# Attention phase rescheduled: score maxima turned and kept one unit ahead, output projection moved to even units, with the waits on their shared PSUM banks regrouped

A Trainium2 kernel in raw Bass, reviewed for correctness before it was run.

## The reference

~~~python
import numpy as np
import jax
import jax.numpy as jnp
def _softmax(x, axis=-1):
    return jax.nn.softmax(x, axis=axis)
def _gelu(x):
    return jax.nn.gelu(x, approximate=True)
def _silu(x):
    return jax.nn.silu(x)
def _sigmoid(x):
    return jax.nn.sigmoid(x)
def _layernorm(x, axis=-1, eps=1e-05):
    m = jnp.mean(x, axis=axis, keepdims=True)
    v = jnp.var(x, axis=axis, keepdims=True)
    return (x - m) / jnp.sqrt(v + eps)
def _scatter_add(tgt, idx, src, axis=0):
    return tgt.at[idx].add(src)
def _segment_sum(src, seg, n):
    return jax.ops.segment_sum(src, seg, n)
kernel_name = 'mk_xattn_ffn_d1_seqx_r4_e16a37'
def setup_inputs(seed: int=0):
    np.random.seed(seed)
    _w = jnp.asarray
    def _rec_inputs():
        import jax
        import jax.numpy as jnp
        _rk = jax.random.key(seed)
        x = -0.0002928 + 1 * jax.random.normal(jax.random.fold_in(_rk, 1), (128, 128, 256), jnp.float32)
        _lenS = 128 - jax.random.randint(jax.random.fold_in(_rk, 7), (128,), 0, max(1, 128 // 4) + 1, jnp.int32)
        _lenS2 = 128 - jax.random.randint(jax.random.fold_in(_rk, 8), (128,), 0, max(1, 128 // 4) + 1, jnp.int32)
        _ctx_1024P = jax.random.normal(jax.random.fold_in(_rk, 11), (128, 16, 256), jnp.float32)
        _ctx_1024c = jax.random.dirichlet(jax.random.fold_in(_rk, 511), 0.3 * jnp.ones((16,), jnp.float32), (128, 128))
        _ctx_1024t = jnp.einsum('bsk,bkd->bsd', _ctx_1024c, _ctx_1024P)
        _ctx_1024t = _ctx_1024t * jax.lax.rsqrt(jnp.mean(jnp.square(_ctx_1024t)) + 1e-12) * 0.953939
        ctx_1024 = -1.39393e-06 + 0.999914 * (_ctx_1024t + 0.3 * jax.random.normal(jax.random.fold_in(_rk, 611), (128, 128, 256), jnp.float32))
        return (x, ctx_1024)
    x, ctx_1024 = _rec_inputs()
    def _L0_xattn_setup():
        import jax, jax.numpy as jnp
        import numpy as np
        B, T, D, H = (2, 512, 256, 16)
        DH = D // H
        key = jax.random.key(seed)
        ks = jax.random.split(key, 11)
        s = 1.0 / np.sqrt(D)
        return {'q': jax.random.normal(ks[0], (B, T, D), jnp.float32), 'k': jax.random.normal(ks[1], (B, T, D), jnp.float32), 'v': jax.random.normal(ks[2], (B, T, D), jnp.float32), 'wq_w': jax.random.normal(ks[3], (D, D), jnp.float32) * s, 'wq_b': jnp.zeros((D,), jnp.float32), 'wk_w': jax.random.normal(ks[4], (D, D), jnp.float32) * s, 'wk_b': jnp.zeros((D,), jnp.float32), 'wv_w': jax.random.normal(ks[5], (D, D), jnp.float32) * s, 'wv_b': jnp.zeros((D,), jnp.float32), 'wo_w': jax.random.normal(ks[6], (D, D), jnp.float32) * s, 'wo_b': jnp.zeros((D,), jnp.float32)}
    _L0_xattn_all = _L0_xattn_setup()
    _L0_xattn_in = {k: v for k, v in _L0_xattn_all.items() if k in ('wq_w', 'wq_b', 'wk_w', 'wk_b', 'wv_w', 'wv_b', 'wo_w', 'wo_b')}
    del _L0_xattn_all
    def _L0_ffn_setup():
        import jax, jax.numpy as jnp
        import numpy as np
        B, T, D, E, H = (8, 512, 256, 8, 64)
        LN_EPS = 1e-05
        key = jax.random.key(seed)
        ks = jax.random.split(key, 4)
        return {'x': jax.random.normal(ks[0], (B, T, D), dtype=jnp.float32), 'Wg': jax.random.normal(ks[1], (E, D), dtype=jnp.float32) * 0.02, 'ln_scale': jnp.ones((E, D), dtype=jnp.float32), 'ln_bias': jnp.zeros((E, D), dtype=jnp.float32), 'W1': jax.random.normal(ks[2], (E, D, H), dtype=jnp.float32) * 0.02, 'b1': jnp.zeros((E, H), dtype=jnp.float32), 'W2': jax.random.normal(ks[3], (E, H, D), dtype=jnp.float32) * 0.02, 'b2': jnp.zeros((E, D), dtype=jnp.float32)}
    _L0_ffn_all = _L0_ffn_setup()
    _L0_ffn_in = {k: v for k, v in _L0_ffn_all.items() if k in ('Wg', 'ln_scale', 'ln_bias', 'W1', 'b1', 'W2', 'b2')}
    del _L0_ffn_all
    return {'x': x, 'ctx_1024': ctx_1024, 'L0_xattn_wq_w': _L0_xattn_in['wq_w'], 'L0_xattn_wq_b': _L0_xattn_in['wq_b'], 'L0_xattn_wk_w': _L0_xattn_in['wk_w'], 'L0_xattn_wk_b': _L0_xattn_in['wk_b'], 'L0_xattn_wv_w': _L0_xattn_in['wv_w'], 'L0_xattn_wv_b': _L0_xattn_in['wv_b'], 'L0_xattn_wo_w': _L0_xattn_in['wo_w'], 'L0_xattn_wo_b': _L0_xattn_in['wo_b'], 'L0_ffn_Wg': _L0_ffn_in['Wg'], 'L0_ffn_ln_scale': _L0_ffn_in['ln_scale'], 'L0_ffn_ln_bias': _L0_ffn_in['ln_bias'], 'L0_ffn_W1': _L0_ffn_in['W1'], 'L0_ffn_b1': _L0_ffn_in['b1'], 'L0_ffn_W2': _L0_ffn_in['W2'], 'L0_ffn_b2': _L0_ffn_in['b2']}
def reference(x, ctx_1024, L0_xattn_wq_w, L0_xattn_wq_b, L0_xattn_wk_w, L0_xattn_wk_b, L0_xattn_wv_w, L0_xattn_wv_b, L0_xattn_wo_w, L0_xattn_wo_b, L0_ffn_Wg, L0_ffn_ln_scale, L0_ffn_ln_bias, L0_ffn_W1, L0_ffn_b1, L0_ffn_W2, L0_ffn_b2):
    import jax
    import jax.numpy as jnp
    def _L0_xattn_ref(q, k, v, wq_w, wq_b, wk_w, wk_b, wv_w, wv_b, wo_w, wo_b):
        import jax, jax.numpy as jnp
        import numpy as np
        B, T, D, H = (2, 512, 256, 16)
        DH = D // H
        b, t, d = q.shape
        wq = (q @ wq_w.T + wq_b).reshape(b, t, H, DH)
        wk = (k @ wk_w.T + wk_b).reshape(b, t, H, DH)
        wv = (v @ wv_w.T + wv_b).reshape(b, t, H, DH)
        scores = jnp.einsum('bthd,bshd->bhts', wq, wk) / jnp.sqrt(jnp.float32(DH))
        probs = jax.nn.softmax(scores, axis=-1)
        attn = jnp.einsum('bhts,bshd->bthd', probs, wv)
        attn = attn.reshape(b, t, d)
        return attn @ wo_w.T + wo_b
    def _L0_ffn_ref(x, Wg, ln_scale, ln_bias, W1, b1, W2, b2):
        import jax, jax.numpy as jnp
        import numpy as np
        B, T, D, E, H = (8, 512, 256, 8, 64)
        LN_EPS = 1e-05
        Bs, Ts, Ds = x.shape
        xt = x.reshape(Bs * Ts, Ds)
        logits = xt @ Wg.T
        top1 = jnp.argmax(logits, axis=-1)
        mu = jnp.mean(xt, axis=-1, keepdims=True)
        var = jnp.mean(jnp.square(xt - mu), axis=-1, keepdims=True)
        xhat = (xt - mu) * jax.lax.rsqrt(var + LN_EPS)
        n_experts = Wg.shape[0]
        def body(y, p):
            s_e, b_e, w1, bb1, w2, bb2, eid = p
            h = jax.nn.gelu((xhat * s_e + b_e) @ w1 + bb1, approximate=False)
            out = h @ w2 + bb2
            mask = (top1 == eid)[:, None].astype(out.dtype)
            return (y + mask * out, None)
        y0 = jnp.zeros_like(xt)
        y, _ = jax.lax.scan(body, y0, (ln_scale, ln_bias, W1, b1, W2, b2, jnp.arange(n_experts)))
        return y.reshape(Bs, Ts, Ds)
    x = x + _L0_xattn_ref(_layernorm(x, axis=-1), ctx_1024, ctx_1024, L0_xattn_wq_w, L0_xattn_wq_b, L0_xattn_wk_w, L0_xattn_wk_b, L0_xattn_wv_w, L0_xattn_wv_b, L0_xattn_wo_w, L0_xattn_wo_b)
    x = x + _L0_ffn_ref(_layernorm(x, axis=-1), L0_ffn_Wg, L0_ffn_ln_scale, L0_ffn_ln_bias, L0_ffn_W1, L0_ffn_b1, L0_ffn_W2, L0_ffn_b2)
    return x
_drawn_inputs = setup_inputs
def setup_inputs(seed=0):
    import zlib
    import numpy as np
    out = dict(_drawn_inputs(seed))
    spreads = {'L0_xattn_wq_b': (0.0, 0.327),
     'L0_xattn_wk_b': (0.0, 2.0),
     'L0_xattn_wv_b': (0.0, 0.1),
     'L0_xattn_wo_b': (0.0, 0.1),
     'L0_ffn_ln_scale': (1.0, 0.6),
     'L0_ffn_ln_bias': (0.0, 2.0),
     'L0_ffn_b1': (0.0, 0.8),
     'L0_ffn_b2': (0.0, 0.1)}
    factors = {}
    for name, (base, spread) in spreads.items():
        noise = np.random.default_rng([zlib.crc32(name.encode()), seed]).standard_normal(out[name].shape)
        drawn = base * np.exp(spread * noise) if base else spread * noise
        out[name] = jnp.asarray(drawn.astype(out[name].dtype))
    for name, factor in factors.items():
        out[name] = (out[name] * factor).astype(out[name].dtype)
    return out
~~~

## The kernel before

This version passed the check below.

Parts that the change does not touch are left out, as marked.

~~~python
from contextlib import ExitStack
import concourse.bass as bass
from concourse import mybir
F32 = mybir.dt.float32
F32R = mybir.dt.float32r
BF16 = mybir.dt.bfloat16
ALU = mybir.AluOpType
ACT = mybir.ActivationFunctionType
AX_X = mybir.AxisListType.X
P = 128
EPS = 1e-5
FAR = -float(2**30)
def at(pair, per_group, group, k):
    return pair * (2 * per_group) + (group * per_group + k)
def wait(engine, semaphore, value):
    if not isinstance(value, int) or value > 0:
        engine.wait_ge(semaphore, value)
def index(engine, value):
    return value if isinstance(value, int) else engine.snap(value)
def in_register(engine, value):
    return value if isinstance(value, int) else engine.to_reg(value)
def xattn_moe(nc, x, ctx_in, wq, bq, wk, bk, wv, bv, wo, bo, wg, ln_s, ln_b, w1, b1, w2, b2, out):
    BATCH, T, D = x.shape
    E, _, HID = w1.shape
    DH = 16
    H = D // DH
    C = D // P
    HC = H // C
    GB = 4
    GT = GB * T
    GROUPS = BATCH // GB
    PAIRS = GROUPS // 2
    UNITS = GB * C
    MC = E * HID // P
    EC = P // HID
    assert T == P and D == 256 and GROUPS % 2 == 0 and PAIRS > 2 and GROUPS * GB == BATCH
    Q_PARTS = (0, 0, 0, 1, 1, 2)
    K_PARTS = (0, 1, 2, 0, 1, 0)
    NPROD = len(Q_PARTS)
    KP = NPROD * DH
    PACK = 16 * NPROD
    EP = 32
    HP = 2 * DH
    ITEMS = 10
# ... lines 45 to 47 left out
    parts_dram = [[nc.dram_tensor(f"{z}_parts_scratch{n}", [3, D, GT], BF16, kind="Internal").ap()
                   for n in range(2)] for z in "qk"]
    x2_dram = nc.dram_tensor("x2_scratch", [BATCH, T, D], F32, kind="Internal").ap()
    x2_v = x2_dram.rearrange("(g b) t d -> g t b d", b=GB)
    with ExitStack() as stack:
        def sb(name, shape, dt=F32):
            return stack.enter_context(nc.sbuf_tensor(name, shape, dt))
        def sem(name):
            return stack.enter_context(nc.semaphore(name))
# ... lines 57 to 103 left out
        SPLIT = ((0, 0), (0, 1), (1, 0))
# ... lines 105 to 117 left out
        def psum(name, shape, dt=F32):
            return stack.enter_context(nc.psum_tensor(name, shape, dt))
# ... lines 120 to 137 left out
        s_bn, s_mv, s_ve, s_rstd, s_xn, s_xb = (sem(n) for n in (
            "bn_stats_done", "mean_var_done", "var_eps_done", "rstd_done", "xn_done", "xb_done"))
        s_tl = sem("transposed_lo_done")
        s_pp, s_pe = sem("projection_in_psum"), sem("projection_kept")
        s_r, s_mid, s_lo = sem("remainder_done"), sem("mid_done"), sem("lo_done")
        s_s, s_red, s_hi, s_mp, s_mt, s_mte, s_st, s_exp, s_pv, s_rc, s_nrm = (sem(n) for n in (
            "scores_ready", "max_done", "max_hi_done", "max_parts_done", "max_transposed", "max_kept",
            "scoresT_ready", "exp_done", "pv_ready", "recip_done", "attn_normed"))
        s_uv, s_tpv = sem("pvT_kept"), sem("pv_transposed")
        s_at, s_ath, s_ate = sem("attn_transposed"), sem("attnT_hi_done"), sem("attnT_kept")
        s_y, s_x2 = sem("wo_ready"), sem("x2_done")
        CONSTS = 3 + E + 1 + 2 + 2 + 7
        SETUP_DVE = C + 8 + 4
        SLICES = [((1, 4), (1, 5)), ((1, 6), (1, 7)), (), ((1, 8),), (), ((1, 9),), ((2, 0), (2, 1)), ((2, 2), (2, 3))]
        MIDS = {0: 0, 1: 1}
# ... lines 153 to 157 left out
        FIRST, LAST = 0, PAIRS - 1
        def pairs(engine, group_step):
            for n in range(2):
                group_step(FIRST, n, True, False)
            with engine.Fori(FIRST + 1, LAST) as pair:
                for n in range(2):
                    group_step(pair, n, False, False)
            for n in range(2):
                group_step(LAST, n, False, True)
        f_ld = [sem(f"ffn_x2_loaded{n}") for n in range(2)]
        f_st = [sem(f"ffn_out_stored{n}") for n in range(2)]
# ... lines 169 to 176 left out
        GK = 5
# ... lines 178 to 183 left out
        def ffn_sync(sp):
# ... lines 185 to 194 left out
            load(0, 1)
            def group(pair, n, is_first, is_last):
                if not is_last:
                    load(pair, n + 2)
                store(pair, n)
# ... lines 200 to 202 left out
        def ffn_pool(pool):
# ... lines 204 to 226 left out
            lo_of_xT(0, 0)
            def group(pair, n, is_first, is_last):
                more = not (is_last and n == 1)
                if not is_last:
                    norm(pair, n + 2)
                if more:
                    lo_of_xT(pair, n + 1)
            pairs(pool, group)
        def ffn_act(act):
# ... lines 236 to 252 left out
            for c in range(C):
                keep_xT(0, 0, c)
            def group(pair, n, is_first, is_last):
                keep_onehot(pair, n)
                for m in range(MC):
                    gelu(pair, n, m)
                    if m == 1 and not (is_last and n == 1):
                        copy(pair, n + 1)
                if not (is_last and n == 1):
                    for c in range(C):
                        keep_xT(pair, n + 1, c)
            pairs(act, group)
        def ffn_dve(dve):
# ... lines 266 to 324 left out
            keep_logits(0, 0)
            def group(pair, n, is_first, is_last):
                more = not (is_last and n == 1)
                route(pair, n)
                if more:
                    normalise(pair, n + 1)
                for m in range(MC):
                    split_hidden(pair, n, m)
                if not is_last:
                    stats_of(pair, n + 2)
                add(pair, n, 0)
                if more:
                    split_xT(pair, n + 1)
                add(pair, n, 1)
                if more:
                    keep_logits(pair, n + 1)
                add(pair, n, 2)
                add(pair, n, 3)
            pairs(dve, group)
        def ffn_pe(pe):
# ... lines 345 to 400 left out
            turn_logits(0, 0)
            def group(pair, n, is_first, is_last):
                more = not (is_last and n == 1)
                hidden(pair, n, 0)
                turn_onehot(pair, n)
# ... lines 406 to 408 left out
                for m in range(2, MC):
                    hidden(pair, n, m)
                    mask(pair, n, m)
                if more:
                    for c in range(C):
                        turn(pair, n + 1, c)
                for b in range(GB):
                    output(pair, n, b)
                    if b == 1 and more:
                        gate(pair, n + 1)
                if more:
                    turn_logits(pair, n + 1)
            pairs(pe, group)
        block = stack.enter_context(nc.Block())
        @block.sync
        def _(sp):
# ... lines 425 to 428 left out
            def load_c(pair, g):
                src = c_v[index(sp, pair * 2 + g)]
                wait(sp, s_pp, at(pair, ITEMS, g - 1, 2))
                sp.dma_start(cin[:], src).then_inc(ld_c, 16)
            def store_x2(pair, g):
# ... lines 434 to 436 left out
            def store_parts(pair, g, z):
                wait(sp, s_lo, at(pair, 2, g, z + 1))
                there = parts_dram[z][g % 2]
                sp.dma_start(there.rearrange("n (c p) t -> p n c t", p=P), parts[z][:]).then_inc(st_parts[z], 16)
            def pack(pair, g, z):
                there = parts_dram[z][g % 2]
                wait(sp, st_parts[z], at(pair, 16, g, 16))
                for n, part in enumerate((Q_PARTS, K_PARTS)[z]):
                    sp.dma_start(packed[z][g % 2][n * DH:(n + 1) * DH, :, :],
                                 there[part].rearrange("(h d) t -> d h t", d=DH)).then_inc(pk[z][g % 2], 16)
            for n, v in enumerate((bq, bk, bv)):
                sp.dma_start(rows[n * C:(n + 1) * C, :], v.rearrange("(c p) -> c p", p=P)).then_inc(s_small, 16)
# ... lines 449 to 466 left out
            for z in range(2):
                store_parts(0, 0, z)
                pack(0, 0, z)
            def group(pair, g, is_first, is_last):
                more = not (is_last and g == 1)
                if not is_last:
                    load_x(pair, g + 2)
                    load_c(pair, g + 2)
                if more:
                    for z in range(2):
                        store_parts(pair, g + 1, z)
                        pack(pair, g + 1, z)
                if not (is_first and g == 0):
                    store_x2(pair, g - 1)
            pairs(sp, group)
            store_x2(LAST, 1)
            for n in range(2):
                sp.wait_ge(st_x2[n], 16 * PAIRS)
            ffn_sync(sp)
        @block.gpsimd
        def _(pool):
# ... lines 488 to 514 left out
            def lo_of_k(pair, n):
                pool.wait_ge(s_mid, at(pair, 2, n, 2))
                g.tensor_tensor(parts[1][:, 2, :, :], z32[1][:], parts[1][:, 1, :, :], ALU.subtract).then_inc(s_lo, 1)
            def residual(pair, n):
                pool.wait_ge(s_xn, at(pair, GB, n, GB))
                wait(pool, st_x2[n % 2], (pair + n // 2) * 16)
# ... lines 521 to 524 left out
            pool.wait_ge(s_set, SETUP_DVE)
            residual(0, 0)
            norm(0, 1)
            lo_of_k(0, 0)
            def group(pair, n, is_first, is_last):
                if not (is_last and n == 1):
                    lo_of_k(pair, n + 1)
                if not is_last:
                    norm(pair, n + 2)
                if not (is_last and n == 1):
                    residual(pair, n + 1)
            pairs(pool, group)
            ffn_pool(pool)
        @block.scalar
        def _(act):
            a = nc.scalar
            def keep_max(pair, n, u):
                act.wait_ge(s_mt, at(pair, UNITS, n, u + 1))
                a.copy(negmaxT[u % 2][0:2 * HC, :], maxT_ps).then_inc(s_mte, 1)
            def keep_pvT(pair, n, b):
                act.wait_ge(s_pv, at(pair, UNITS, n, C * (b + 1)))
                wait(act, s_tpv, at(pair, GB, n, b))
                a.copy(uvT[:], pv_ps[:]).then_inc(s_uv, 1)
            def item(pair, n, k):
                act.wait_ge(s_pp, at(pair, ITEMS, n, k + 1))
                ps = pp_ps[k % 2]
                if k < 4:
                    last = a.copy((cT, xT)[k // 2][0][:, k % 2, :].bitcast(F32R), ps[:])
                elif k < 8:
                    z, m = (k - 4) // 2, k % 2
                    if m == 0:
                        wait(act, s_lo, at(pair, 2, n - 1, z + 1))
                        wait(act, st_parts[z], at(pair, 16, n - 1, 16))
                    bias = cols[:, z * C + m:z * C + m + 1]
                    a.activation(z32[z][:, m, :], ps[:], ACT.Identity, bias=bias)
                    last = a.activation(parts[z][:, 0, m, :], ps[:], ACT.Identity, bias=bias)
                else:
                    b = 2 * (k - 8)
                    last = a.copy(v1[n % 2][:, b:b + 2, :, 0:DH],
                                  ps[:].rearrange("p (b h d) -> p b h d", b=2, d=DH))
                last.then_inc(s_pe, 1)
            def mid(pair, n, z):
                act.wait_ge(s_r, at(pair, 2, n, z + 1))
                a.copy(parts[z][:, 1, :, :], z32[z][:]).then_inc(s_mid, 1)
            def exp(pair, n, u):
                act.wait_ge(s_st, at(pair, UNITS, n, u + 1))
                wait(act, s_pv, at(pair, UNITS, n, u - 1))
                a.activation(pT[u % 2][:], st_ps[:], ACT.Exp, scale=DH ** -0.5).then_inc(s_exp, 1)
            def items(pair, n, u, is_last):
                for ahead, k in SLICES[u]:
                    if not is_last or n + ahead < 2:
                        item(pair, n + ahead, k)
            for k, (dst, width) in enumerate(weight_banks):
                act.wait_ge(s_wt, k + 1)
                a.copy(dst, pp_ps[k % 2][0:P, 0:width]).then_inc(s_wtc, 1)
            act.wait_ge(s_set, SETUP_DVE)
            for k in range(ITEMS):
                item(0, 0, k)
                if k == 8:
                    mid(0, 0, 0)
            mid(0, 0, 1)
            for k in range(4):
                item(0, 1, k)
            def group(pair, n, is_first, is_last):
                more = not (is_last and n == 1)
                for u in range(UNITS):
                    keep_max(pair, n, u)
                    if u % 2 == 1:
                        if u > 1:
                            keep_pvT(pair, n, u // 2 - 1)
                        elif not (is_first and n == 0):
                            keep_pvT(pair, n - 1, GB - 1)
                    if u > 1:
                        exp(pair, n, u)
                    items(pair, n, u, is_last)
                    if u <= 1:
                        exp(pair, n, u)
                    if more and u in MIDS:
                        mid(pair, n + 1, MIDS[u])
            pairs(act, group)
            keep_pvT(LAST, 1, GB - 1)
            ffn_act(act)
        @block.vector
        def _(dve):
            v = nc.vector
            step = [0]
            def setup(ins):
                step[0] += 1
                ins.then_inc(s_set, 1)
                dve.wait_ge(s_set, step[0])
            def stats_of(pair, n):
                dve.wait_ge(ld_x[n % 2], (pair + n // 2 + 1) * 16)
                for b in range(GB):
                    v.bn_stats(stats[:, b, :], xin[n % 2][:, b, :]).then_inc(s_bn, 1)
                for b in range(GB):
                    count = in_register(dve, at(pair, GB, n, b + 1))
                    dve.wait_ge(s_const, 1)
                    dve.wait_ge(s_bn, count)
                    v.bn_aggr(mv[:, b, :], stats[:, b, :]).then_inc(s_mv, 1)
            def normalise(pair, n):
                dve.wait_ge(s_rstd, at(pair, 1, n, 1))
                wait(dve, s_pp, at(pair, ITEMS, n - 1, 4))
                for b in range(GB):
                    v.tensor_scalar(xn[:, b, :], xin[n % 2][:, b, :], mv[:, b, 0:1], rstd[:, b:b + 1],
                                    ALU.subtract, ALU.mult).then_inc(s_xn, 1)
            def remainder(pair, n, z):
                dve.wait_ge(s_pe, at(pair, ITEMS, n, 6 + 2 * z))
                v.tensor_tensor(z32[z][:], z32[z][:], parts[z][:, 0, :, :], ALU.subtract).then_inc(s_r, 1)
            def lo(pair, n, z):
                dve.wait_ge(s_mid, at(pair, 2, n, z + 1))
                v.tensor_tensor(parts[z][:, 2, :, :], z32[z][:], parts[z][:, 1, :, :],
                                ALU.subtract).then_inc(s_lo, 1)
            def maxima(pair, n, u):
                dve.wait_ge(s_s, at(pair, UNITS, n, u + 1))
                v.tensor_reduce(negmax[u % 2][:], s_ps[:].rearrange("p (h s) -> p h s", s=P), AX_X, ALU.max,
                                negate=True).then_inc(s_red, 1)
                dve.wait_ge(s_red, at(pair, UNITS, n, u + 1))
                wait(dve, s_mt, at(pair, UNITS, n, u - 1))
                v.tensor_copy(negmax_p[u % 2][:, 0:HC], negmax[u % 2][:]).then_inc(s_hi, 1)
                dve.wait_ge(s_hi, at(pair, UNITS, n, u + 1))
                v.tensor_tensor(negmax_p[u % 2][:, HC:2 * HC], negmax[u % 2][:], negmax_p[u % 2][:, 0:HC],
                                ALU.subtract).then_inc(s_mp, 1)
# ... lines 647 to 653 left out
            def keep_attn(pair, n, b):
# ... lines 655 to 657 left out
                from_ps = attnT_ps.rearrange("p (c t) -> p c t", c=C)
                v.tensor_copy(hi[:].bitcast(F32R), from_ps).then_inc(s_ath, 1)
                dve.wait_ge(s_ath, at(pair, GB, n, b + 1))
                v.tensor_tensor(lo[:].bitcast(F32R), from_ps, hi[:], ALU.subtract).then_inc(s_ate, 1)
            def lower(pair, n, k):
                hi, lo = (cT, xT)[k // 2]
                dve.wait_ge(s_pe, at(pair, ITEMS, n, k + 1))
                v.tensor_tensor(lo[:, k % 2, :].bitcast(F32R), pp_ps[k % 2][:], hi[:, k % 2, :],
                                ALU.subtract).then_inc(s_tl, 1)
            def residual(pair, n, b):
                dve.wait_ge(s_y, at(pair, GB, n, b + 1))
                if b == 0:
# ... lines 670 to 680 left out
                dve.wait_ge(s_wtc, k + 1)
                v.tensor_tensor(w[1][:].rearrange("p c d -> p (c d)").bitcast(F32R), pp_ps[k % 2][:],
                                w[0][:].rearrange("p c d -> p (c d)"), ALU.subtract).then_inc(s_wl, 1)
            stats_of(0, 0)
            dve.wait_ge(s_wt, len(weight_banks) + 1)
            dve.wait_ge(s_wtc, len(weight_banks))
            for m in range(MC):
                for e in range(EC):
                    r = slice(e * HID, (e + 1) * HID)
                    v.tensor_tensor(c1[r, m:m + 1], pp_ps[0][r, EC * m + e:EC * m + e + 1],
                                    cols[r, 3 * C + m:3 * C + m + 1], ALU.add)
            for c in range(C):
                ls = ecols[:, c, E:2 * E].unsqueeze(2).broadcast_to([P, E, HID])
                setup(v.tensor_tensor(w1s[:, c, :, :], w1s[:, c, :, :], ls, ALU.mult))
            for full, upper, rest in ((w1s.rearrange("p c e h -> p (c e h)"), w1_hi[:].rearrange("p c e h -> p (c e h)"),
                                  w1_lo[:].rearrange("p c e h -> p (c e h)")),
                                 (w2s.rearrange("p m d -> p (m d)"), w2_hi[:].rearrange("p m d -> p (m d)"),
                                  w2_lo[:].rearrange("p m d -> p (m d)"))):
                setup(v.tensor_copy(upper.bitcast(F32R), full))
                setup(v.tensor_tensor(rest.bitcast(F32R), full, upper, ALU.subtract))
            setup(v.memset(wg_pad[:].rearrange("p c e -> p (c e)"), 0.0))
            setup(v.tensor_copy(wg_pad[:, :, 0:E], ecols[:, :, 0:E]))
            setup(v.tensor_copy(b2p[:], b2f[:]))
            setup(v.tensor_tensor(b2r[:], b2f[:], b2p[:], ALU.subtract))
            for k in (1, 2):
                setup(v.tensor_copy(b2p[k * EP:(k + 1) * EP, :], b2r[k * EP:(k + 1) * EP, :]))
            r = slice(2 * EP, 3 * EP)
            setup(v.tensor_tensor(b2p[r, :], b2r[r, :], b2p[r, :], ALU.subtract))
            dve.wait_ge(s_wt, len(weight_banks) + 2)
            setup(v.tensor_copy(bo_all[:], pp_ps[1][:, 0:D]))
            normalise(0, 0)
            for k in range(4):
                lower(0, 0, k)
            remainder(0, 0, 0)
            remainder(0, 0, 1)
            lo(0, 0, 0)
            stats_of(0, 1)
            normalise(0, 1)
            for k in range(4):
                lower(0, 1, k)
            maxima(0, 0, 0)
            def group(pair, n, is_first, is_last):
                more = not (is_last and n == 1)
                for u in range(UNITS):
                    if u % 2 == 0:
                        if u > 2:
                            residual(pair, n, u // 2 - 2)
                        elif not (is_first and n == 0):
                            residual(pair, n - 1, GB - 2 + u // 2)
                    if u + 1 < UNITS:
                        maxima(pair, n, u + 1)
                    elif more:
                        maxima(pair, n + 1, 0)
                    if more and u == 0:
                        remainder(pair, n + 1, 0)
                    if not is_last and u == 6:
                        for k in range(2):
                            lower(pair, n + 2, k)
                    if u % 2 == 1:
                        done = (n, u // 2 - 1) if u > 1 else (n - 1, GB - 1)
                        there = u > 1 or not (is_first and n == 0)
                        if more and u == 1:
                            lo(pair, n + 1, 0)
                        if there:
                            norm(pair, *done)
                        if not is_last and u == 7:
                            lower(pair, n + 2, 2)
                        if there:
                            keep_attn(pair, *done)
                        if not is_last and u == 7:
                            lower(pair, n + 2, 3)
                        if more and u == 1:
                            remainder(pair, n + 1, 1)
                    if not is_last:
                        if u == 3:
                            stats_of(pair, n + 2)
                        if u == 5:
                            normalise(pair, n + 2)
            pairs(dve, group)
            residual(LAST, 1, GB - 2)
            norm(LAST, 1, GB - 1)
            keep_attn(LAST, 1, GB - 1)
            residual(LAST, 1, GB - 1)
            ffn_dve(dve)
        @block.tensor
        def _(pe):
            t = nc.tensor
            def scores(pair, n, u):
                b, m = u // C, u % C
                tok = slice(b * T, (b + 1) * T)
                if u == 0:
                    for z in range(2):
                        pe.wait_ge(pk[z][n % 2], (pair + n // 2 + 1) * PACK)
                wait(pe, s_red, at(pair, UNITS, n, u))
                for j in range(HC):
                    h = m * HC + j
                    mm = t.matmul(s_ps[:, j * P:(j + 1) * P], packed[0][n % 2][:, h, tok],
                                  packed[1][n % 2][:, h, tok], start=True, stop=True)
                mm.then_inc(s_s, 1)
            def turn_max(pair, n, u):
                pe.wait_ge(s_mp, at(pair, UNITS, n, u + 1))
                if u % 2 == 0:
                    wait(pe, s_ate, at(pair, GB, n, u // 2 - 1))
                t.transpose(maxT_ps, negmax_p[u % 2][:], ident_bf[:]).then_inc(s_mt, 1)
            def turn_attn(pair, n, b):
                pe.wait_ge(s_nrm, at(pair, GB, n, b + 1))
                for c in range(C):
                    mm = t.transpose(attnT_ps[:, c * P:(c + 1) * P], attn[:, c * HC:(c + 1) * HC, :], ident[:])
                mm.then_inc(s_at, 1)
            def scoresT(pair, n, u):
                b, m = u // C, u % C
                tok = slice(b * T, (b + 1) * T)
                pe.wait_ge(s_mte, at(pair, UNITS, n, u + 1))
                wait(pe, s_exp, at(pair, UNITS, n, u))
                for j in range(HC):
                    h = m * HC + j
                    o = st_ps[:, j * P:(j + 1) * P]
                    t.matmul(o, packed[1][n % 2][:, h, tok], packed[0][n % 2][:, h, tok],
                             start=True, stop=False)
                    mm = t.matmul(o, head_sel[:, j, :], negmaxT[u % 2][:], start=False, stop=True)
                mm.then_inc(s_st, 1)
            def values(pair, n, u):
                b, m = u // C, u % C
                pe.wait_ge(s_exp, at(pair, UNITS, n, u + 1))
                if m == 0:
                    wait(pe, s_nrm, at(pair, GB, n, b))
                if u == 0:
                    pe.wait_ge(s_pe, at(pair, ITEMS, n, ITEMS))
                for j in range(HC):
                    h = m * HC + j
                    strip, block = h % 4 * HP, h // 4 * P
                    mm = t.matmul(pv_ps[strip:strip + HP, block:block + P], v1[n % 2][:, b, h, :],
                                  pT[u % 2][:, j * P:(j + 1) * P], start=True, stop=True)
                mm.then_inc(s_pv, 1)
            def turn_pv(pair, n, b):
                pe.wait_ge(s_uv, at(pair, GB, n, b + 1))
                for k in range(4):
                    mm = t.transpose(pv_ps[:, k * P:(k + 1) * P], uvT[:, k * P:(k + 1) * P], ident[:])
                mm.then_inc(s_tpv, 1)
            def project_out(pair, n, b, now, keeps):
                pe.wait_ge(s_ate, at(pair, GB, n, b + 1))
                if keeps:
                    pe.wait_ge(s_pe, at(pair, ITEMS, now + 1, keeps))
                if keeps > ITEMS:
                    pe.wait_ge(s_tl, at(pair, 4, now + 2, keeps - ITEMS))
                wait(pe, s_x2, at(pair, GB, n, b - 1))
                for c in range(C):
                    for i, j in SPLIT:
                        mm = t.matmul(y_ps(b), aT[b % 2][i][:, c, :].bitcast(F32R), woT[j][:, c, :].bitcast(F32R),
                                      start=(c == 0 and i == j), stop=(c == C - 1 and i == 1))
                mm.then_inc(s_y, 1)
            def item(pair, n, k):
                ps = pp_ps[k % 2]
                if k == 0:
                    pe.wait_ge(ld_c, at(pair, 16, n, 16))
                if k == 2:
                    pe.wait_ge(s_xn, at(pair, GB, n, GB))
                wait(pe, s_pe, at(pair, ITEMS, n, k - 1))
                if k in (2, 3):
                    pe.wait_ge(s_tl, at(pair, 4, n, k - 1))
                if k == 4:
                    pe.wait_ge(s_tl, at(pair, 4, n, 4))
                if k in (0, 1):
                    wait(pe, s_x2, at(pair, GB, n - 2, k + 1))
                if k == 4:
                    wait(pe, s_x2, at(pair, GB, n - 2, 3))
                if k == 9:
                    wait(pe, s_x2, at(pair, GB, n - 2, 4))
                if k < 4:
                    for b in range(GB):
                        mm = t.transpose(ps[:, b * T:(b + 1) * T],
                                         (cin, xn)[k // 2][:, b, k % 2 * P:(k % 2 + 1) * P], ident[:])
                elif k < 8:
                    w, src = ((wqT, xT), (wkT, cT))[(k - 4) // 2]
                    for c in range(C):
                        for i, j in SPLIT:
                            mm = t.matmul(ps[:], w[i][:, c, k % 2 * P:(k % 2 + 1) * P].bitcast(F32R),
                                          src[j][:, c, :].bitcast(F32R),
                                          start=(c == 0 and i == j), stop=(c == C - 1 and i == 1))
                else:
                    for b in range(2):
                        tok = (2 * (k - 8) + b) * T
                        for c in range(C):
                            for i, j in SPLIT:
                                mm = t.matmul(ps[:, b * D:(b + 1) * D], cT[i][:, c, tok:tok + T].bitcast(F32R),
                                              wvT[j][:, c, :].bitcast(F32R),
                                              start=(c == 0 and i == j), stop=(c == C - 1 and i == 1))
                mm.then_inc(s_pp, 1)
            def items(pair, n, u, is_last):
                for ahead, k in SLICES[u]:
                    if not is_last or n + ahead < 2:
                        item(pair, n + ahead, k)
            pe.wait_ge(s_const, CONSTS)
            pe.wait_ge(s_small, 16 * 11)
            pe.wait_ge(s_w, 16 * 7)
            sources = [xn[:, 0:C, :], xn[:, C:2 * C, :], z32[0][:, 0, :].rearrange("p (c d) -> p c d", c=C),
                       z32[0][:, 1, :].rearrange("p (c d) -> p c d", c=C)]
            for k, w in enumerate(sources):
                if k >= 2:
                    pe.wait_ge(s_wtc, k - 1)
                    pe.wait_ge(s_wl, k - 1)
                for ci in range(C):
                    for co in range(C):
                        mm = t.transpose(pp_ps[k % 2][:, ci * D + co * P:ci * D + (co + 1) * P],
                                         w[:, co, ci * P:(ci + 1) * P], ident[:])
                mm.then_inc(s_wt, 1)
            pe.wait_ge(s_wtc, 3)
            pe.wait_ge(s_wl, 3)
            NR = 3 * C + MC
            t.transpose(pp_ps[0][:, 0:NR], rows[:], ident[0:NR, 0:NR]).then_inc(s_wt, 1)
            pe.wait_ge(s_wtc, 4)
            pe.wait_ge(s_wl, 4)
            for c in range(C):
                mm = t.transpose(pp_ps[1][:, c * 3 * E:(c + 1) * 3 * E], erows[:, c * P:(c + 1) * P],
                                 ident[0:3 * E, 0:3 * E])
            mm.then_inc(s_wt, 1)
            pe.wait_ge(s_wtc, 6)
            for m in range(MC):
                for c in range(C):
                    mm = t.matmul(pp_ps[0][:, EC * m:EC * (m + 1)], w1s[:, c, EC * m:EC * (m + 1), :],
                                  ecols[:, c, 2 * E + EC * m:2 * E + EC * (m + 1)], start=(c == 0), stop=(c == C - 1))
            mm.then_inc(s_wt, 1)
            for c in range(C):
                for part in range(2):
                    t.matmul(pp_ps[1][:, 0:D], cols[:, 2 * C + c:2 * C + c + 1].broadcast_to([P, P]), woT[part][:, c, :],
                             start=(c == 0 and part == 0), stop=False)
            t.matmul(pp_ps[1][:, 0:D], ones_row[:], bo_row[:], start=False, stop=True).then_inc(s_wt, 1)
            pe.wait_ge(s_set, SETUP_DVE)
            for k in range(ITEMS):
                item(0, 0, k)
            for k in range(4):
                item(0, 1, k)
            scores(0, 0, 0)
            def group(pair, n, is_first, is_last):
                more = not (is_last and n == 1)
                for u in range(UNITS):
                    done = (n, u // 2 - 1) if u > 1 else (n - 1, GB - 1)
                    there = u % 2 == 1 and (u > 1 or not (is_first and n == 0))
                    turn_max(pair, n, u)
                    if u + 1 < UNITS:
                        scores(pair, n, u + 1)
                    elif more:
                        scores(pair, n + 1, 0)
                    if u <= 1:
                        items(pair, n, u, is_last)
                        if there:
                            turn_pv(pair, *done)
                        scoresT(pair, n, u)
                    else:
                        scoresT(pair, n, u)
                        if there:
                            turn_pv(pair, *done)
                        items(pair, n, u, is_last)
                    if there:
                        turn_attn(pair, *done)
                    if u > 0:
                        values(pair, n, u - 1)
                    elif not (is_first and n == 0):
                        values(pair, n - 1, UNITS - 1)
                    if there:
                        keeps = {1: 8, 3: 9, 5: 10, 7: 10 if is_last else 13}[u] if more else 0
                        project_out(pair, *done, n, keeps)
            pairs(pe, group)
            values(LAST, 1, UNITS - 1)
            turn_pv(LAST, 1, GB - 1)
            turn_attn(LAST, 1, GB - 1)
            project_out(LAST, 1, GB - 1, 2, 0)
            ffn_pe(pe)
_INS = ['x', 'ctx_1024'] + ['L0_xattn_' + n for n in ('wq_w', 'wq_b', 'wk_w', 'wk_b', 'wv_w', 'wv_b', 'wo_w', 'wo_b')] + \
    ['L0_ffn_' + n for n in ('Wg', 'ln_scale', 'ln_bias', 'W1', 'b1', 'W2', 'b2')]
def kernel(**inputs):
    import numpy as _np
    import concourse.bacc as _bacc
    from concourse import mybir as _mybir
    from concourse.bass_utils import run_bass_kernel_spmd as _run
    nc = _bacc.Bacc("TRN2", target_bir_lowering=False, num_devices=1)
    arrays, args = {}, []
    for name in _INS:
        a = _np.ascontiguousarray(inputs[name])
        arrays[f"in_{name}_dram"] = a
        args.append(nc.dram_tensor(f"in_{name}_dram", a.shape, _mybir.dt.from_np(a.dtype), kind="ExternalInput").ap())
    shape = inputs["x"].shape
    args.append(nc.dram_tensor("out_0_dram", shape, _mybir.dt.float32, kind="ExternalOutput").ap())
    xattn_moe(nc, *args)
    r = _run(nc, [arrays], core_ids=[0])
    return r.results[0]["out_0_dram"]
~~~

## The change

The change shortens the serial chain inside each attention unit. The transposed maximum for the next unit is produced on the tensor engine and copied out by the scalar engine one unit early, so `scoresT` rarely waits for it. The output projection moves to the following even unit and starts its two high-part products as soon as the high part of the transposed attention is kept, joining the low part afterwards. The vector engine takes the next maxima before most residual additions, and bank waits are restated to suit the new order.

~~~diff
--- before.py
+++ after.py
@@ -584,22 +584,27 @@
                     mid(0, 0, 0)
             mid(0, 0, 1)
             for k in range(4):
                 item(0, 1, k)
+            keep_max(0, 0, 0)
             def group(pair, n, is_first, is_last):
                 more = not (is_last and n == 1)
                 for u in range(UNITS):
-                    keep_max(pair, n, u)
+                    nxt = (n, u + 1) if u + 1 < UNITS else (n + 1, 0) if more else None
                     if u % 2 == 1:
                         if u > 1:
                             keep_pvT(pair, n, u // 2 - 1)
                         elif not (is_first and n == 0):
                             keep_pvT(pair, n - 1, GB - 1)
                     if u > 1:
                         exp(pair, n, u)
                     items(pair, n, u, is_last)
+                    if u == 1:
+                        keep_max(pair, *nxt)
                     if u <= 1:
                         exp(pair, n, u)
+                    if nxt and u != 1:
+                        keep_max(pair, *nxt)
                     if more and u in MIDS:
                         mid(pair, n + 1, MIDS[u])
             pairs(act, group)
             keep_pvT(LAST, 1, GB - 1)
@@ -721,17 +726,18 @@
             maxima(0, 0, 0)
             def group(pair, n, is_first, is_last):
                 more = not (is_last and n == 1)
                 for u in range(UNITS):
-                    if u % 2 == 0:
-                        if u > 2:
-                            residual(pair, n, u // 2 - 2)
-                        elif not (is_first and n == 0):
-                            residual(pair, n - 1, GB - 2 + u // 2)
+                    if u == 0 and not (is_first and n == 0):
+                        residual(pair, n - 1, GB - 2)
                     if u + 1 < UNITS:
                         maxima(pair, n, u + 1)
                     elif more:
                         maxima(pair, n + 1, 0)
+                    if u == 2 and not (is_first and n == 0):
+                        residual(pair, n - 1, GB - 1)
+                    if u > 2 and u % 2 == 0:
+                        residual(pair, n, u // 2 - 2)
                     if more and u == 0:
                         remainder(pair, n + 1, 0)
                     if not is_last and u == 6:
                         for k in range(2):
@@ -778,10 +784,8 @@
                                   packed[1][n % 2][:, h, tok], start=True, stop=True)
                 mm.then_inc(s_s, 1)
             def turn_max(pair, n, u):
                 pe.wait_ge(s_mp, at(pair, UNITS, n, u + 1))
-                if u % 2 == 0:
-                    wait(pe, s_ate, at(pair, GB, n, u // 2 - 1))
                 t.transpose(maxT_ps, negmax_p[u % 2][:], ident_bf[:]).then_inc(s_mt, 1)
             def turn_attn(pair, n, b):
                 pe.wait_ge(s_nrm, at(pair, GB, n, b + 1))
                 for c in range(C):
@@ -817,16 +821,18 @@
                 for k in range(4):
                     mm = t.transpose(pv_ps[:, k * P:(k + 1) * P], uvT[:, k * P:(k + 1) * P], ident[:])
                 mm.then_inc(s_tpv, 1)
             def project_out(pair, n, b, now, keeps):
-                pe.wait_ge(s_ate, at(pair, GB, n, b + 1))
+                pe.wait_ge(s_ath, at(pair, GB, n, b + 1))
                 if keeps:
                     pe.wait_ge(s_pe, at(pair, ITEMS, now + 1, keeps))
-                if keeps > ITEMS:
-                    pe.wait_ge(s_tl, at(pair, 4, now + 2, keeps - ITEMS))
+                if keeps == 3:
+                    pe.wait_ge(s_tl, at(pair, 4, now + 1, 3))
                 wait(pe, s_x2, at(pair, GB, n, b - 1))
-                for c in range(C):
-                    for i, j in SPLIT:
+                for i, j in SPLIT:
+                    if i == 1:
+                        pe.wait_ge(s_ate, at(pair, GB, n, b + 1))
+                    for c in range(C):
                         mm = t.matmul(y_ps(b), aT[b % 2][i][:, c, :].bitcast(F32R), woT[j][:, c, :].bitcast(F32R),
                                       start=(c == 0 and i == j), stop=(c == C - 1 and i == 1))
                 mm.then_inc(s_y, 1)
             def item(pair, n, k):
@@ -910,38 +916,47 @@
                 item(0, 0, k)
             for k in range(4):
                 item(0, 1, k)
             scores(0, 0, 0)
+            turn_max(0, 0, 0)
             def group(pair, n, is_first, is_last):
                 more = not (is_last and n == 1)
                 for u in range(UNITS):
+                    before = not (is_first and n == 0)
+                    nxt = (n, u + 1) if u + 1 < UNITS else (n + 1, 0) if more else None
                     done = (n, u // 2 - 1) if u > 1 else (n - 1, GB - 1)
-                    there = u % 2 == 1 and (u > 1 or not (is_first and n == 0))
-                    turn_max(pair, n, u)
-                    if u + 1 < UNITS:
-                        scores(pair, n, u + 1)
-                    elif more:
-                        scores(pair, n + 1, 0)
+                    turns = u % 2 == 1 and (u > 1 or before)
+                    if nxt:
+                        scores(pair, *nxt)
+                    if u % 2 == 0 and (u > 2 or before):
+                        turned = (n, u // 2 - 2) if u > 2 else (n - 1, GB - 2 + u // 2)
+                        project_out(pair, *turned, n, {0: 3, 2: 8, 4: 9, 6: 10}[u] if more else 0)
                     if u <= 1:
                         items(pair, n, u, is_last)
-                        if there:
+                        if turns:
                             turn_pv(pair, *done)
+                        if u == 1:
+                            turn_max(pair, *nxt)
                         scoresT(pair, n, u)
                     else:
                         scoresT(pair, n, u)
-                        if there:
+                        if turns:
                             turn_pv(pair, *done)
                         items(pair, n, u, is_last)
-                    if there:
-                        turn_attn(pair, *done)
+                        if nxt and u % 2 == 1:
+                            turn_max(pair, *nxt)
                     if u > 0:
                         values(pair, n, u - 1)
-                    elif not (is_first and n == 0):
+                    elif before:
                         values(pair, n - 1, UNITS - 1)
-                    if there:
-                        keeps = {1: 8, 3: 9, 5: 10, 7: 10 if is_last else 13}[u] if more else 0
-                        project_out(pair, *done, n, keeps)
+                    if turns:
+                        if nxt:
+                            pe.wait_ge(s_mte, at(pair, UNITS, nxt[0], nxt[1] + 1))
+                        turn_attn(pair, *done)
+                    if u % 2 == 0:
+                        turn_max(pair, *nxt)
             pairs(pe, group)
+            project_out(LAST, 1, GB - 2, 2, 0)
             values(LAST, 1, UNITS - 1)
             turn_pv(LAST, 1, GB - 1)
             turn_attn(LAST, 1, GB - 1)
             project_out(LAST, 1, GB - 1, 2, 0)
~~~

## The check

The check is the build for the chip, then a run in the instruction-level simulator with its race detector on. The run must end, and the outputs must be finite and agree with the reference within bounds. The ways it can end:

A. it passes
B. a data race: two accesses to the same memory (SBUF, PSUM or DRAM) that nothing orders, a PSUM bank conflict among them
C. a semaphore race: a wait that different increments can meet, or an increment or clear that is not ordered with a wait and can change what the wait sees
D. deadlock or hang: instructions wait on each other for ever, whether the build finds the cycle, the simulator stops, or the run times out
E. NaN or inf turns up in an output or on the way
F. wrong values: finite, but they differ from the reference by more than the check allows
G. a read of memory that was never written or still holds another tile's data, or an access out of bounds
H. the build refuses the kernel: no space, an operand or instruction that the hardware rules do not allow, or a check of the builder such as low-precision accumulation
I. the chip stops the program with an error

## The review, before the run

**`maxT_ps`, a single PSUM region.** PE writes it in `turn_max` and ACT reads it in `keep_max`. Each `turn_max(n, v+1)` must follow `keep_max(n, v)`. Formerly `scoresT(n, u)` supplied this through `pe.wait_ge(s_mte, at(pair, UNITS, n, u + 1))`, because it always ran before the next `turn_max`.

- Even u: `turn_max(nxt)` still follows `scoresT(u)`. Safe.
- u = 3, 5, 7: `turn_max` follows `scoresT(u)`. Safe.
- u = 1: `if u == 1: turn_max(pair, *nxt)` precedes `scoresT(pair, n, u)`. So `turn_max(n,2)` is issued before the wait that covers `keep_max(n,1)`, and something else must order the two.

In ordinary groups `turn_pv(n-1,3)` does it. It waits on `s_uv` from `keep_pvT(n-1,3)`, which ACT runs after `keep_max(n,1)`. In-order completion on ACT carries the order.

In group (0,0) `turns` is false at u = 1, so there is no `turn_pv` and ACT has no `keep_pvT`. The remaining paths are:

- ACT order: items (1,4), (1,5), `exp(0,0)`, `keep_max(0,1)`, `mid(1,0)`, then item (1,6).
- PE order: `turn_max(0,1)`, `scores(0,2)`, items (1,6) and (1,7), `turn_max(0,2)`.
- Item (1,7) waits for `s_pe` >= 16. That is the copy of item (1,5), which comes before `keep_max(0,1)`. The copy of (1,6), which comes after it, would be count 17.
- `turn_max(0,2)` waits for `s_mp` >= 3. `maxima(0,2)` depends on `s_s` >= 3 and `s_mt` >= 1. The latter covers only `turn_max(0,0)`.
- The last ACT event DVE has seen is `s_pe` >= 16, in `remainder(1,0)`. `lo(1,0)`, with its `s_mid` wait, comes after `maxima(0,2)`.
- PE's last `s_mte` wait is >= 1, in `scoresT(0,0)`.

No chain reaches `keep_max(0,1)`. The ACT read and the PE write of the same bytes and bank are unordered once, in the first group. Items 6 and 7 probably keep them apart in time, so the values would likely be right, but time is not an order. The Trainium skill's PSUM page asks for semaphore guards per bank and quadrant for such a pair.

**`attnT_ps` against `maxT_ps`, handled as sharing a bank.** The `s_ate` wait left `turn_max`, but `project_out` now waits for `s_ate` before the even unit's `turn_max`. For example, `turn_attn(n,0)` at u=3 is followed by `project_out(n,0)` and then `turn_max(n,5)` at u=4. Before `turn_attn`, the new `s_mte` wait covers the latest `keep_max`. Safe.

**`pp_ps` shared by items and y.** The old waits place y(b) in `pp_ps[b % 2]`.

- y(n-1,2) waits for 3 copies and `s_tl` 3, so item 2 has left bank 0.
- y(n-1,3) waits for 8, y(n,0) for 9, y(n,1) for 10; each covers the last item in its bank.
- Items 4, 9, 0 and 1 wait for the matching `s_x2`.
- In the last group, keeps of 0 are covered by earlier waits.

**Projection numerics.** The one `start` is still the first matmul, (0,0) with c=0, and `stop` is on the last. The low part waits for `s_ate`. Only the summation order changes.

**Other buffers.**

- `negmaxT[u%2]`: `keep_max(v)` waits for `turn_max(v)`, which PE issues after `scoresT(v-2)`. Safe.
- `negmax_p`: its `s_mt` wait is unchanged and sufficient.
- `aT[b%2]`: `residual(b-2)` still precedes `keep_attn(b)` on DVE and waits for `s_y`. Safe.
- `pT`, `st_ps`, `s_ps`, `pv_ps`: their waits are unchanged and match the new order.

**Deadlock.** The new `s_mte` wait at odd u needs `keep_max(nxt)`, whose `turn_max` comes earlier in PE order. ACT's preceding copies and exps have their PE producers earlier too. `residual(n,1)` follows `maxima(n,7)`, and `scores(n,7)` precedes `project_out(n,1)`. No cycle found. `nxt` is never None where it is unpacked. The tail runs the missing `project_out(LAST, 1, GB - 2, 2, 0)`, so `s_y` totals agree.

**Least trusted place:** `turn_max(0,2)` in the first group.

Chances: A 13%, B 79%, C 2%, D 3%, E 0.5%, F 1%, G 0.5%, H 0.5%, I 0.5%.

Forecast: B

## The result

The version failed with a data race.

~~~text
PsumBankConflict: PSUM bank conflict (core 0): PE WRITE(t_ps) and the earlier Activation READ(t_ps) both use PSUM bank 5, partitions 0-31, and nothing orders them: the earlier instruction is Activation instruction #33 and engine PE is only synchronized with Activation instructions through #31. Two engines may not access one 2048-byte PSUM bank within the same 32-partition quadrant at the same time, reads included and whether or not their bytes overlap (here partitions 0-15 on Activation and 0-15 on PE): the bank is one single-ported RAM per partition and the hardware does not arbitrate. On trn2 the NEFF runs to completion and NRT reports TRAINIUM_NC_ERROR_TYPE_PSUM_COLLISION (NRT_EXEC_COMPLETED_WITH_ERR, code 1004), a colliding read can return corrupted data and a colliding Activation or DVE write is mostly dropped; measured for every pairing of a PE write, an Activation read or write and a DVE read or write in one block, clean across quadrants and across banks. Order the two with a semaphore wait, or put them on different banks. (neuron-cc's scheduler fences such pairs, in a pass concourse does not run; Tile serializes the accesses to each PSUM bank.)
Prior Instruction I-660 : ACT TensorCopy wait:S[max_transposed]>=2 out=[dt.bfloat16@negmaxT1_set:[[128, 16], [1, 128]]] in=[dt.bfloat16@t_ps_set+512:[[1024, 16], [1, 128]]]  update:S[max_kept]++1
Current Instruction I-3154 :  PE Matmult wait:S[max_parts_done]>=3 out=[dt.bfloat16@t_ps_set+512:[[1024, 16], [1, 128]]] in=[dt.bfloat16@ident_bf_set:[[128, 128], [1, 128]], dt.bfloat16@negmax_p0_set:[[16, 128], [1, 16]]] start_tensor_calc=True stop_tensor_calc=True is_transpose=True tile_size=(128, 32) tile_position=(0, 0)  update:S[max_transposed]++1
~~~

## The repair

A later version passed the same check. Against the failing version:

~~~diff
--- before.py
+++ after.py
@@ -779,18 +779,19 @@
                         pe.wait_ge(pk[z][n % 2], (pair + n // 2 + 1) * PACK)
                 wait(pe, s_red, at(pair, UNITS, n, u))
                 for j in range(HC):
                     h = m * HC + j
                     mm = t.matmul(s_ps[:, j * P:(j + 1) * P], packed[0][n % 2][:, h, tok],
                                   packed[1][n % 2][:, h, tok], start=True, stop=True)
                 mm.then_inc(s_s, 1)
             def turn_max(pair, n, u):
                 pe.wait_ge(s_mp, at(pair, UNITS, n, u + 1))
+                wait(pe, s_mte, at(pair, UNITS, n, u))
                 t.transpose(maxT_ps, negmax_p[u % 2][:], ident_bf[:]).then_inc(s_mt, 1)
             def turn_attn(pair, n, b):
                 pe.wait_ge(s_nrm, at(pair, GB, n, b + 1))
                 for c in range(C):
                     mm = t.transpose(attnT_ps[:, c * P:(c + 1) * P], attn[:, c * HC:(c + 1) * HC, :], ident[:])
                 mm.then_inc(s_at, 1)
             def scoresT(pair, n, u):
                 b, m = u // C, u % C
                 tok = slice(b * T, (b + 1) * T)
~~~

## Why

The region at fault is `maxT_ps`. The message shows it as `t_ps` in PSUM bank 5, partitions 0-15. PE writes it in `turn_max` and ACT reads it in `keep_max`, so each `turn_max` must come after the `keep_max` of the unit before.

In the version before, no line in `turn_max` said this. It followed from PE order: `turn_max(n, u)` stood at the head of unit u, after `scoresT(n, u-1)`. That `scoresT` had already executed `pe.wait_ge(s_mte, at(pair, UNITS, n, u + 1))` for unit u-1.

The change kept that order at every unit except u = 1, where these lines put the transpose ahead of the wait:

- `if u == 1:` / `turn_max(pair, *nxt)`
- `scoresT(pair, n, u)`

The two instructions in the message can be identified.

- The ACT copy waits `S[max_transposed]>=2` and writes `negmaxT1`. That is `keep_max(0, 0, 1)`.
- The PE transpose waits `S[max_parts_done]>=3` and reads `negmax_p0`. That is `turn_max(0, 0, 2)`.

The ACT numbers also fit a count from the code. The weight copies number six, since PE raises `s_wt` six times before its `pe.wait_ge(s_wtc, 6)`. Items (0,0) to (0,9) take 14 instructions, the two `mid` copies 2, items (1,0) to (1,3) 4, and `keep_max(0, 0, 0)` 1. Items (1,4) and (1,5) take 4, which makes 31. `exp(0, 0, 0)` is then #32 and `keep_max(0, 0, 1)` is #33.

PE is "only synchronized with Activation instructions through #31". Before the transpose, the latest ACT event PE waits for is in `item` (1,7): `wait(pe, s_pe, at(pair, ITEMS, n, k - 1))`, which is 16. The sixteenth `s_pe` increment is the last instruction of item (1,5), #31.

The transpose's own wait, `s_mp` >= 3, adds nothing. On that path DVE has waited for `s_pe` >= 16 in `remainder` and for `s_mt` >= 1, neither of which reaches #33.

By the code, groups after the first are ordered by a side path. At u = 1, `turn_pv` waits for `s_uv` from a `keep_pvT` that ACT issues after `keep_max(n, 1)`. In group (0,0) `before` is false, so `turns` is false and that path is absent.

The repair is one line in `turn_max`: `wait(pe, s_mte, at(pair, UNITS, n, u))`. For unit 2 of the first group it waits for 2, which is the increment of `keep_max(0, 0, 1)`. It is a cure: the PE write cannot start until the ACT read has completed. For the very first unit the value is 0, and `wait` emits nothing.

It closes no cycle: the PE work that `keep_max(0, 0, 1)` and the ACT instructions before it wait for, such as `turn_max(0, 0, 1)`, `scoresT(0, 0, 0)` and items (1,4) and (1,5), is all earlier in PE order. `scoresT(0, 0, 1)` waits for the same count directly afterwards, so this PE wait moves forward by one step of the code.

The rest of the change stands as it was in the version that passed: the moved `project_out`, the `keeps` numbers, the split `s_ath` and `s_ate` waits, the `s_ate` wait taken out of `turn_max`, and the new residual order. None of these caused this failure.

The evidence does not settle whether the two accesses overlapped in time in the simulator. It also does not isolate the side path in later groups, since no run shows a repair limited to the first group.

## On a chip

It could do harm on a chip. The Trainium skill's PSUM page says that two engines on one bank and quadrant at once raise `PSUM_COLLISION` (status 1004) and that a colliding read mostly gets wrong data, which here would be the maxima of unit 1. Whether the ACT copy and the PE transpose would in fact coincide depends on timing that nothing shown measures.

## The review in hindsight

The review was right, and it named the same pair that the tool reported: `keep_max(0,1)` on ACT and `turn_max(0,2)` on PE.

The deciding step was refusing to treat all units alike. It saw that inside the group loop `turn_max(pair, *nxt)` precedes `scoresT(pair, n, u)` only at u = 1, found the replacement order through `turn_pv` and `s_uv`, and then asked whether that path exists in group (0,0), where `turns` is false. It then closed the other paths with counts: `s_pe` >= 16 stops at item (1,5), and `s_mp` >= 3 carries no later ACT event. Those counts agree with the tool's "through #31" against "#33".

One remark was not worked out: "Items 6 and 7 probably keep them apart in time" is an estimate without numbers. The review did not rest the forecast on it.

## What to carry to other kernels

When an instruction is moved ahead of its neighbour, list the waits that the neighbour performed and ask which of them protected the moved instruction's buffer. If an unrelated wait now carries that order, check that it exists in the first and last trips, where conditionals may remove it. A wait placed inside the function that overwrites the buffer moves with the call; check that its count reaches the buffer's last reader and that it closes no cycle at each place of the call. For PSUM, an ACT read and a PE write of one bank and quadrant need a semaphore order, even when other work seems to separate them.
